# A change to a kernel

A Trainium2 kernel in raw Bass. Each change is traced through the code before it is run; then its result is given, and at the end why.

## The inputs

From the reference program:

~~~python
kernel_name = 'mk_flamingo_gated_d2_seqx_r2_f53e9f'
~~~

The reference program's inputs, by name, type and shape:

~~~text
x: float32 [8, 512, 512]
ctx_1024: float32 [8, 120, 512]
mask_BxS2_ik0: int32 [8, 120]
g_xattn: float32 [2]
g_ffn: float32 [2]
L0_xattn_W_q: float32 [512, 512]
L0_xattn_W_k: float32 [512, 512]
L0_xattn_W_v: float32 [512, 512]
L0_xattn_W_o: float32 [512, 512]
L0_ffn_Wc: float32 [512, 32, 4]
L0_ffn_bc: float32 [32, 4]
L0_ffn_W1: float32 [32, 4, 512, 32]
L0_ffn_b1: float32 [32, 4, 32]
L0_ffn_W2: float32 [32, 4, 512, 32]
L0_ffn_b2: float32 [32, 4, 512]
L1_xattn_Wq: float32 [512, 512]
L1_xattn_bq: float32 [512]
L1_xattn_Wk: float32 [512, 512]
L1_xattn_bk: float32 [512]
L1_xattn_Wv: float32 [512, 512]
L1_xattn_bv: float32 [512]
L1_xattn_Wo: float32 [512, 512]
L1_xattn_bo: float32 [512]
L1_ffn_W_r: float32 [512, 512]
L1_ffn_W_k: float32 [512, 512]
L1_ffn_W_v: float32 [512, 512]
L1_ffn_mu_r: float32 [512]
L1_ffn_mu_k: float32 [512]
~~~

## The kernel

This version passes the check below. Parts that the changes do not touch are left out, as marked.

~~~python
from collections import namedtuple
from contextlib import ExitStack
import concourse.bass as bass
import numpy as np
from concourse import mybir
ALU = mybir.AluOpType
ACT = mybir.ActivationFunctionType
AX = mybir.AxisListType
F32 = mybir.dt.float32
F32R = mybir.dt.float32r
I32 = mybir.dt.int32
P = 128
# ... lines 13 to 15 left out
C = D // P
# ... lines 17 to 30 left out
def f(ap):
    return ap.bitcast(F32)
# ... lines 33 to 48 left out
             ("a1_x", (X_SPAN, 8 * KB), "f_dif"), ("a1_x", (2 * X_SPAN, 8 * KB), "f_xmkh"),
             ("a1_xth", (-32, 16 * KB + 32), "f_xt f_xmkl"), ("a1_qh", (0, 8 * KB), "f_xmrh"),
             ("a1_ql", (0, 8 * KB), "f_xmrl"), ("a1_bc", (0, 16 * KB), "f_wh2 f_wl2"),
             ("a1_woh", (0, 16 * KB), "f_kh f_kl"), ("a1_ath", (0, 8 * KB), "f_th"), ("a1_atl", (0, 8 * KB), "f_ka f_kk"),
             ("a1_pvs", (0, 4 * KB), "f_tmp"), ("e_b1", (0, 400), "f_mu f_gate f_stats f_mv f_mark f_ve f_rstd")]
HALF = B // 2
Engines = namedtuple("Engines", "sync gpsimd scalar vector tensor")
LN_STEPS = 4
QUERIES_AFTER = {23: (0, 1), 24: (2,), 26: (3,)}
MAXIMA_AFTER = {n: ((n - 24) // 2, (0, 1) if n % 2 == 0 else (2, 3)) for n in range(24, 32)}
MERGE_AT, WEIGHT_AT, NORM_AT, QUERIES_AT, ROWS_AT = 41, 43, 45, (47, 49, 51, 53), 58
MAXIMA_AT = {49 + n: (n // 2, (0, 1) if n % 2 == 0 else (2, 3)) for n in range(8)}
Ahead = namedtuple("Ahead", "load_weights load_first load_keys load_second load_output_weight constants first_norm query_weights_high query_weights_low first_norm_high "
                            "first_norm_low begin_act begin_dve begin_pe")
Begun = namedtuple("Begun", "load_ahead gather emptied evict_act evict_dve on_act chosen")
Behind = namedtuple("Behind", "load act dve pe")
Front = namedtuple("Front", "cleared half_written written groups_read spare_banks banks")
Prepared = namedtuple("Prepared", "load_x load_weight load_constants high_parts low_parts tanh_gate power first_token "
                                  "mixes_low transposed mixes_high stats_first variance_first norm_first mixes_first transposes banks_back")
class Place:
    def __init__(self, nc, start, end):
        self.nc, self.here, self.end, self.at = nc, start, end, {}
    def __call__(self, name, shape, dt=F32):
        at = -(-self.here // 32) * 32
        self.here = at + 4 * int(np.prod(shape[1:]))
        assert self.here <= self.end, (name, self.here - self.end)
        self.at[name] = at
        return self.nc.alloc_sbuf_tensor_at(name, shape, dt, offset=at)
    def over(self, name, shape, other, dt=F32):
        return self.nc.alloc_sbuf_tensor_at(name, shape, dt, offset=self.at[other])
class Steps:
    def __init__(self, eng, sem, base=0):
        self.eng, self.sem, self.base, self.n = eng, sem, base, 0
    def count(self, ins):
        ins.then_inc(self.sem, 1)
        self.n += 1
    def link(self, ins):
        self.count(ins)
        self.eng.wait_ge(self.sem, self.base + self.n)
class Semaphores:
    def __init__(self, nc):
        self.nc, self.held = nc, []
    def __call__(self, name):
        self.held.append(self.nc.alloc_semaphore(name=name))
        return self.held[-1]
    def passed(self, first, last):
        old = self.held[first:last]
        numbers = [s.num for s in old]
        assert numbers == list(range(numbers[0], numbers[-1] + 1))
        del self.held[first:last]
        for s in old:
            self.nc.release_semaphore(s)
        return range(numbers[0], numbers[-1] + 1)
def three_passes(pe, out, lhs, rhs, ready=None, begun=False):
    for c in range(C):
        if ready is not None:
            ready(c)
        (ah, al), (bh, bl) = lhs(c), rhs(c)
        pe.matmul(out, ah, bh, start=(c == 0 and not begun), stop=False)
        pe.matmul(out, ah, bl, start=False, stop=False)
        last = pe.matmul(out, al, bh, start=False, stop=(c == C - 1))
    return last
def keys_and_values(nc, sb, sem, bank, ctx_t, weights, biases, mask, mask_t, x, kh_d, kl_d, v_d, norms_d, following):
    N = B * S2
    HALF = N // 2
    NB, NK, NV, NX = 4, 3, 4, 2
    NORMS = 3
    w_hl = [(sb(f"kv_wh{i}", [P, C, D], F32R), sb(f"kv_wl{i}", [P, C, D], F32R)) for i in range(3)]
    wh, wl = [a for a, _ in w_hl], [a for _, a in w_hl]
    raw = [sb.over(f"kv_raw{i}", [P, C, D], f"kv_wl{i}") for i in range(3)]
    ch, cl, craw = sb("kv_ch", [P, C, N], F32R), sb("kv_cl", [P, C, N], F32R), sb("kv_craw", [P, C, N])
    held, dropped = sb("kv_held", [P, N]), sb("kv_dropped", [P, N])
    fill = held
    kh, kl = sb("kv_kh", [P, NK, HALF], F32R), sb("kv_kl", [P, NK, HALF], F32R)
    vo = sb("kv_vo", [S2, NV, D + 1])
    bk, bv, bv_hl, low_row = sb("kv_bk", [P, C]), sb("kv_bv", [2, D]), sb("kv_bv_hl", [2, D], F32R), sb("kv_low_row", [2, 1])
    one, ones = sb("kv_one", [2, S2]), sb("kv_ones", [2, S2], F32R)
    mcol_i, vm = sb("kv_mcol_i", [S2, B], I32), sb("kv_vm", [S2, B])
    share, empty, mean = sb("kv_share", [P, B]), sb("kv_empty", [P, B]), sb("kv_mean", [P, C, B])
    stats, mv, mark = sb("kv_stats", [P, NT, 6]), sb("kv_mv", [P, NT, 2]), sb("kv_mark", [P, 1])
# ... lines 129 to 135 stand in the diff
    k_st, v_st = [sem(f"kv_k_st{i}") for i in range(NK)], [sem(f"kv_v_st{i}") for i in range(NV)]
    mask_in, held_done, vm_done, bv_done = sem("kv_mask_in"), sem("kv_held_done"), sem("kv_vm_done"), sem("kv_bv_done")
    filled, new_hi, new_lo = (sem("kv_" + s) for s in ("filled", "new_hi", "new_lo"))
    x_in, norm_st = [sem(f"kv_x_in{i}") for i in range(NX)], [sem(f"kv_norm_st{i}") for i in range(3)]
# ... lines 140 to 146 stand in the diff
    QUERY_WEIGHT, QUERY_WEIGHT_LOW, BIAS, NORMED_LATER = 18, 21, 8, 25
    def sync(sp):
        def load_w(i):
            sp.dma_start(raw[SLOT[i]][:, :, :], weights[i].rearrange("(c p) n -> p c n", p=P)).then_inc(w_in[i], 16)
        def load_x(j):
            sp.dma_start(xb[:, j % NX], x[j].rearrange("(t p) d -> p t d", p=P)).then_inc(x_in[j % NX], 16)
        def store_norm(j):
# ... lines 154 to 160 stand in the diff
            sp.dma_start(kl_d[lay][rows, cols], f(kl[:, n % NK, :])).then_inc(k_st[n % NK], 16)
        def store_v(lay, u):
            n = 8 * lay + u
# ... lines 164 to 171 stand in the diff
        sp.dma_start(mcol_i[:, :], mask_t).then_inc(mask_in, 16)
        load_x(1)
        sp.dma_start(bk[:, :], biases[0]).then_inc(bias_in, 16)
        sp.dma_start(bv[:, :], biases[1].partition_broadcast(2)).then_inc(bias_in, 16)
        load_w(3)
        for n, (lay, kind, u) in enumerate(units):
            if n == 8:
                for b in range(NB):
                    sp.wait_ge(full[b], 2)
                load_w(2)
            if kind == "v":
                store_v(lay, u)
            else:
                store_k(lay, u)
            if n and n % 4 == 0 and n // 4 <= NORMS:
                store_norm(n // 4 - 1)
            if n % 4 == 2 and n // 4 + NX < NORMS:
                sp.wait_ge(ve_done, n // 4 + 1)
                load_x(n // 4 + NX)
            if n == 9:
                sp.wait_ge(norm_st[0], 16)
                sp.wait_ge(held_done, 1)
                following.load_first(sp)
            if n == 12:
                following.load_weights(sp)
            if n == 17:
                for b in range(NK):
                    sp.wait_ge(k_st[b], 32 * len(range(b, 8, NK)))
                sp.wait_ge(v_st[0], 16)
                following.load_keys(sp)
            if n == 23:
                for stored in norm_st[1:3]:
                    sp.wait_ge(stored, 16)
                following.load_second(sp)
        sp.wait_ge(full[(len(units) - 1) % NB], len(units) // NB)
        following.load_output_weight(sp)
        for i in range(NK):
            sp.wait_ge(k_st[i], 32 * len(range(i, 16, NK)))
        for i in range(NV):
            sp.wait_ge(v_st[i], 16 * 16 // NV)
        sp.wait_ge(norm_st[2], 16 * (NORMS - 2))
    def gpsimd(pool):
        steps = Steps(pool, pchain)
        pool.memset(mhalf[:, :], -0.5)
        pool.memset(vo[:, :, D:D + 1], 1.0)
        pool.memset(one[:, :], 1.0)
        steps.link(pool.memset(low_row[:, :], 0.0))
        steps.link(pool.affine_select(out=low_row[:, :], in_=low_row[:, :], compare_op=ALU.not_equal, fill=-1.0, base=-1,
                                      pattern=[[0, 1]], channel_multiplier=1))
        pool.drain().then_inc(const, 1)
        for n in range(len(units)):
            following.constants(pool, n)
            if n == NORMED_LATER:
                following.first_norm(pool, 1, range(C))
            if n % 4 == 1 and n // 4 < NORMS:
                j = n // 4
                pool.wait_ge(ve_done, j + 1)
                pool.tensor_tensor(norms[:, j, 1, :], ve[:, :], mhalf[:, :], ALU.pow).then_inc(rstd_done, 1)
    def scalar(act):
        def high_parts(i):
            act.wait_ge(w_in[i], 16)
# ... lines 233 to 241 stand in the diff
                high_parts(SPLITS[n])
            if n == QUERY_WEIGHT:
                following.query_weights_high(act)
            if kind == "v" and lay:
                act.wait_ge(full[n % NB], n // NB + 1)
                act.wait_ge(vm_done, 1)
                act.wait_ge(v_st[k], 16 * ((8 + u) // NV))
                act.activation(vo[:, k, D:D + 1], vm[:, u:u + 1], ACT.Copy)
                act.activation(vo[:, k, 0:D], bank[n % NB][0:S2, :], ACT.Copy, scale=vm[:, u:u + 1]).then_inc(v_done, 1)
            else:
                act.wait_ge(full[n % NB], n // NB + 1)
                if kind == "v":
                    if u >= NV:
                        act.wait_ge(v_st[k], 16 * (u // NV))
                    act.wait_ge(const, 1)
                    act.activation(vo[:, k, 0:D], bank[n % NB][0:S2, :], ACT.Copy).then_inc(v_done, 1)
                else:
                    if lay or u >= NK:
                        act.wait_ge(k_st[k], 32 * ((8 * lay + u) // NK))
                    act.activation(kh[:, k, :], bank[n % NB][:, 0:HALF], ACT.Identity,
                                   bias=bk[:, u // 2:u // 2 + 1] if lay else 0.0).then_inc(k_hi, 1)
            if n in NORMED_HIGH:
                following.first_norm_high(act, 0, NORMED_HIGH[n])
            if n == RENEW:
                act.wait_ge(full[n % NB], n // NB + 1)
                for c in range(C):
                    act.wait_ge(filled, c + 1)
                    act.activation(ch[:, c], craw[:, c], ACT.Copy).then_inc(new_hi, 1)
            following.begin_act(act, n)
    def vector(dve):
        steps = Steps(dve, chain)
        def low_parts(hi, lo, whole, count):
            for c in range(C):
                dve.wait_ge(hi_done, count + c + 1)
                dve.tensor_tensor(lo[:, c], whole[:, c], f(hi[:, c]), ALU.subtract).then_inc(lo_done, 1)
        def mask_tables():
            dve.wait_ge(mask_in, 32)
            dve.tensor_scalar(dropped[:, :], mask_i[:, :], 0.0, None, ALU.is_equal)
            steps.link(dve.tensor_scalar(held[:, :], mask_i[:, :], 0.0, None, ALU.not_equal))
            steps.link(dve.tensor_reduce(share[:, :], held[:, :].rearrange("p (b s) -> p b s", s=S2), AX.X, ALU.add))
            dve.tensor_scalar(empty[:, :], share[:, :], 0.0, None, ALU.is_equal)
            steps.link(dve.tensor_scalar(share[:, :], share[:, :], 1.0, None, ALU.max))
            steps.link(dve.reciprocal(share[:, :], share[:, :]))
            dve.drain().then_inc(held_done, 1)
            steps.link(dve.tensor_scalar(vm[:, :], mcol_i[:, :], 0.0, None, ALU.not_equal))
            steps.link(dve.tensor_tensor(vm[:, :], vm[:, :], empty[0:S2, :], ALU.max))
            dve.drain().then_inc(vm_done, 1)
        def norm(j):
            dve.wait_ge(x_in[j % NX], 16 * (j // NX + 1))
            dve.wait_ge(const, 1)
            steps.count(dve.memset(mark[:, :], 0.0))
            for t in range(NT):
                ins = dve.bn_stats(stats[:, t, :], xb[:, j % NX, t, :])
            steps.link(ins)
            steps.count(dve.memset(mark[:, :], 0.0))
            for t in range(NT):
                ins = dve.bn_aggr(mv[:, t, :], stats[:, t, :])
            steps.link(ins)
            if j:
                dve.wait_ge(rstd_done, j)
# ... lines 302 to 308 stand in the diff
                i = SPLITS[n]
                low_parts(wh[SLOT[i]], wl[SLOT[i]], raw[SLOT[i]], C * TURN_OF[i])
            if n == MASKS:
                mask_tables()
            src = bank[n % NB]
            if kind == "k":
                dve.wait_ge(k_hi, 8 * lay + u + 1)
                if lay or u >= NK:
                    dve.wait_ge(k_st[k], 32 * ((8 * lay + u) // NK))
                if lay:
                    dve.scalar_tensor_tensor(out=kl[:, k, :], in0=src[:, 0:HALF], scalar=bk[:, u // 2:u // 2 + 1],
                                             in1=f(kh[:, k, :]), op0=ALU.add, op1=ALU.subtract).then_inc(k_lo, 1)
                else:
                    dve.tensor_tensor(kl[:, k, :], src[:, 0:HALF], f(kh[:, k, :]), ALU.subtract).then_inc(k_lo, 1)
            if n == BIAS:
                dve.wait_ge(bias_in, 32)
                dve.wait_ge(const, 1)
                dve.tensor_copy(ones[:, :], one[:, :])
                steps.link(dve.tensor_copy(bv_hl[:, :], bv[:, :]))
                dve.scalar_tensor_tensor(out=bv_hl[:, :], in0=f(bv_hl[:, :]), scalar=low_row[:, 0:1], in1=bv[:, :],
                                         op0=ALU.mult, op1=ALU.add).then_inc(bv_done, 1)
            if n in KEPT:
                for c in KEPT[n]:
                    ins = dve.tensor_tensor(craw[:, c], craw[:, c], held[:, :], ALU.mult)
                steps.link(ins)
            if n in MEANS:
                for c in MEANS[n]:
                    ins = dve.tensor_reduce(mean[:, c], craw[:, c].rearrange("p (b s) -> p b s", s=S2), AX.X, ALU.add)
                steps.link(ins)
                of = slice(MEANS[n][0], MEANS[n][-1] + 1)
                steps.link(dve.tensor_tensor(mean[:, of], mean[:, of],
                                             share[:, :].unsqueeze(1).broadcast_to([P, len(MEANS[n]), B]), ALU.mult))
            if n in FILLS:
                c = FILLS[n]
                by_batch = lambda a: a.rearrange("p (b s) -> p b s", s=S2)
                if c:
                    dve.wait_ge(filled, c)
                steps.link(dve.tensor_tensor(by_batch(fill[:, :]), by_batch(dropped[:, :]),
                                             mean[:, c].unsqueeze(2).broadcast_to([P, B, S2]), ALU.mult))
                dve.tensor_tensor(craw[:, c], craw[:, c], fill[:, :], ALU.add).then_inc(filled, 1)
            if n in NORMED:
                following.first_norm(dve, 0, NORMED[n])
            if n in NORMED_LOW:
                following.first_norm_low(dve, 0, NORMED_LOW[n])
            if n == QUERY_WEIGHT_LOW:
                following.query_weights_low(dve)
            if n % 4 == 1 and n // 4 < NORMS:
                norm(n // 4)
            if n == RENEW:
                for c in range(C):
                    dve.wait_ge(new_hi, c + 1)
                    dve.tensor_tensor(cl[:, c], craw[:, c], f(ch[:, c]), ALU.subtract).then_inc(new_lo, 1)
            following.begin_dve(dve, n)
    def tensor(pe):
# ... lines 363 to 376 stand in the diff
                elif lay and not u:
                    ready = lambda c: pe.wait_ge(new_lo, c + 1)
                last = three_passes(
                    pe, bank[n % NB][:, 0:HALF],
                    lambda c: (wh[s][:, c, m * P:(m + 1) * P], wl[s][:, c, m * P:(m + 1) * P]),
                    lambda c: (ch[:, c, cols], cl[:, c, cols]), ready)
            else:
                cols = slice(u * S2, (u + 1) * S2)
                if lay:
                    pe.wait_ge(bv_done, 1)
                    pe.matmul(bank[n % NB][0:S2, :], ones[:, :], bv_hl[:, :], start=True, stop=False)
                last = three_passes(pe, bank[n % NB][0:S2, :],
                                    lambda c: (ch[:, c, cols], cl[:, c, cols]),
                                    lambda c: (wh[s][:, c, :], wl[s][:, c, :]), begun=lay == 1)
            last.then_inc(full[n % NB], 1)
            following.begin_pe(pe, n)
    def banks_read(pe):
        pe.wait_ge(k_lo, 16)
    return Engines(sync, gpsimd, scalar, vector, tensor), banks_read
class Tiles:
    def __init__(self, nc, before, rooms):
        self.nc, self.rooms, self.places = nc, rooms, {}
        self.before = {name: at for place in before for name, at in place.at.items()}
    @property
    def at(self):
        return {name: at for place in self.places.values() for name, at in place.at.items()}
    def __call__(self, name, shape, dt=F32):
        for of, (skip, size), names in self.rooms:
            if name in names.split():
                if (of, skip) not in self.places:
                    start = self.before[of] + skip
                    self.places[of, skip] = Place(self.nc, start, start + size)
                return self.places[of, skip](name, shape, dt)
    def over(self, name, shape, other, dt=F32):
        return self.nc.alloc_sbuf_tensor_at(name, shape, dt, offset=self.at[other])
class Uses:
    def __init__(self, before, turn, last, after=(), first=None):
        self.before, self.turn, self.last, self.after = before, turn, last, after
        self.first = turn if first is None else first
    def n(self, i, kind, k):
        known = i is None or isinstance(i, int)
        names = {None: self.before, 0: self.first, B - 1: self.last, B: self.after}.get(i, self.turn) \
            if known else self.turn
        at = [x for x, name in enumerate(names) if name == kind][k]
        if i is None:
            return at
        at += len(self.before)
        if known and i == 0:
            return at
        if known and i == B:
            return at + len(self.first) + len(self.turn) * (B - 2) + len(self.last)
        return i * len(self.turn) + (at + len(self.first) - len(self.turn))
def attention(nc, lay, io, early, late, sem, eight, after, front=None, turned_place=None):
    route, merge = lay == 0, lay == 1
    if route:
        S = Uses(["score"], ["score"] * 3 + ["bc"] + ["max"] * C + ["score"], ["score"] * 3 + ["bc"])
        V = Uses(["q"] * 2, ["pv"] * C + ["q"] * 2 + ["o"] * 2, ["pv"] * C + ["o"] * 2)
        W = Uses(["q"] * 2, ["ln2"] * 2 + ["q"] * 2 + ["o"] * 2, ["ln2"] * 2 + ["o"] * 2, ["ln2"] * 2,
                 ["q"] * 2 + ["o"] * 2)
        TB = Uses(["max"] * 8 + ["mt"], ["ln2"] * 2 + ["logits", "chosen", "mt"], ["ln2"] * 2 + ["logits", "chosen"],
                  ["ln2"] * 2 + ["logits", "chosen"], ["mt"])
    else:
        S = Uses(["score"], ["score"] * 3 + ["ln1", "bc"] + ["max"] * C + ["score"],
                 ["score"] * 3 + ["bc"])
        V = Uses(["ln1"] + ["q"] * 2, ["pv"] * C + ["q"] * 2 + ["o"] * 2, ["pv"] * C + ["o"] * 2)
        W = Uses(["merge"] * 2 + ["ln1"] + ["q"] * 2, ["merge"] * 2 + ["q"] * 2 + ["o"] * 2, ["o"] * 2)
        TB = Uses(["merge"] * 2 + ["ln1"] + ["max"] * 8 + ["mt"], ["merge"] * 2 + ["mt"], [])
    M = Uses(([] if route else ["ln1"]) + ["max"] * 8, ["sum"], ["sum"])
    XS = 3 if merge else 5
    TQ = T // 4
    WV = (("w", W), ("v", V))
    TW = (("t", TB), ("w", W))
    MT = (("m", M), ("t", TB))
    FOUR = (*TW, ("v", V), ("m", M))
    n_ = lambda s: f"a{lay}_{s}"
    shapes = dict(
        wqh=([P, C, D], F32R), wql=([P, C, D], F32R), woh=([P, C, D], F32R), wol=([P, C, D], F32R),
        kl=([P, C, S2], F32R), mpick=([P, C, S2], F32R), kbd=([P, C, HJ * S2], F32R), vals=([S2, D + 1], F32),
        pick=([S2, H, DK], F32), bc=([P, C, P], F32R), mx=([P, NT, HJ, DK], F32), ident=([P, P], F32),
        mhalf=([P, NT], F32), gate=([P, 2], F32), part=([P, 1], F32), stats=([P, NT, 6], F32), mv=([P, NT, 2], F32),
# ... lines 457 to 502 left out
    w_in = [sem(n_(f"w_in{i}")) for i in range(3)]
# ... lines 504 to 537 left out
    def load_x(sp, j, sem_=x_in):
# ... lines 539 to 542 left out
    def load_keys(sp, j):
        cols = bass.ds(j * S2, S2)
        src = io["kh"].rearrange("(c j p) s -> j p c s", p=DK, j=HJ)
        for a in range(HJ):
            sp.dma_start(f(kbd[a * DK:(a + 1) * DK, :, a * S2:(a + 1) * S2]), src[a][:, :, cols])\
              .then_inc(kbd_in, 16)
        sp.dma_start(f(kl[:, :, :]), rows(io["kl"])[:, :, cols]).then_inc(k_in, 16)
    def load_v(sp, j):
        sp.dma_start(v[:, :], io["v"][bass.ds(j * S2, S2), :]).then_inc(v_in, 16)
    def load_experts(sp, j, t):
        of = 0 if isinstance(j, int) and j < HALF else 1
        src = io["rp"][of].rearrange("u (c j a t) s d -> (u c) s j t a d", c=2, a=GT, t=NT)
        for a in range(GT):
            sp.dma_start(rp[:, t, a:a + 1], src[:, :, bass.ds(j - HALF * of, 1), t, a]).then_inc(rp_in[t], 16)
    def load_perm(sp, j):
        sp.dma_start(f(permb[:, :]), io["perm"][:, bass.ds(j * T, T)]).then_inc(permb_in, 16)
    def load_query_weight(sp):
        sp.dma_start(raw_q[:, :, :], rows(io["wq"])).then_inc(w_in[0], 16)
    def load_output_weight(sp):
        sp.dma_start(raw_o[:, :, :], rows(io["wo"])).then_inc(w_in[1], 16)
# ... lines 563 to 565 left out
    def load_weights(sp):
        load_query_weight(sp)
        sp.dma_start(raw_c[:, :, :], rows(io["wc"])).then_inc(w_in[2], 16)
# ... lines 569 to 635 left out
    def query_weights_high(act):
        act.wait_ge(w_in[0], 16)
        for c in range(C):
            act.activation(wqh[:, c], raw_q[:, c], ACT.Copy).then_inc(w_hi[0], 1)
        if route:
            act.wait_ge(w_in[2], 16)
            act.activation(wch[:, :, :], raw_c[:, :, :], ACT.Copy).then_inc(e_hi, 1)
    def query_weights_low(dve):
        low_parts(dve, 0)
        dve.wait_ge(e_hi, 1)
        dve.tensor_tensor(wcl[:, :, :], raw_c[:, :, :], f(wch[:, :, :]), ALU.subtract).then_inc(e_lo, 1)
    def output_weights_high(act):
        act.wait_ge(w_in[1], 16)
        for c in range(C):
            act.activation(woh[:, c], raw_o[:, c], ACT.Copy).then_inc(w_hi[1], 1)
    def low_parts(eng, i):
        hi, lo, raw = ((wqh, wql, raw_q), (woh, wol, raw_o))[i]
        for c in range(C):
            eng.wait_ge(w_hi[i], c + 1)
            eng.tensor_tensor(lo[:, c], raw[:, c], f(hi[:, c]), ALU.subtract).then_inc(w_lo[i], 1)
    def first_norm(pool, j, cs):
# ... lines 657 to 659 left out
        for c in cs:
            pool.wait_ge(xr_in, 32 * (j + 1))
            pool.tensor_tensor(of(c), of(c), mean, ALU.subtract).then_inc(centred, 1)
# ... lines 663 to 665 left out
    def first_norm_high(act, j, cs=range(C)):
        for c in cs:
            act.wait_ge(scaled, C * j + c + 1)
            act.activation(xth[:, c], xr[:, c], ACT.Copy).then_inc(xt_hi, 1)
    def first_norm_low(dve, j, cs=range(C)):
        for c in cs:
            dve.wait_ge(xt_hi, C * j + c + 1)
            dve.tensor_tensor(xtl[:, c], xr[:, c], f(xth[:, c]), ALU.subtract).then_inc(xt_lo, 1)
# ... lines 674 to 682 left out
    def load_behind(sp, u):
# ... lines 684 to 686 left out
        if u == 7:
            load_perm(sp, 0)
            sp.dma_start(b2[:, :], io["b2"]).then_inc(w_in[2], 16)
# ... lines 690 to 816 left out
    def gpsimd(pool):
        if merge:
            constants(pool, 0)
        else:
            low_parts(pool, 1)
# ... lines 822 to 847 left out
        def turn(i):
# ... lines 849 to 866 left out
            if merge and first_turn(i):
                low_parts(pool, 1)
            for q in range(C):
                pool.wait_ge(a_hi, C * i + q + 1)
                pool.tensor_tensor(quarter(atl, q), quarter(pvs, q), f(quarter(ath, q)), ALU.subtract).then_inc(a_lo, 1)
# ... lines 872 to 877 left out
            if merge and last:
                after[0].low_parts(pool, 0)
# ... lines 880 to 886 left out
    def scalar(act, step_of=None):
        def turned_high(i, cs):
            for c in cs:
                k, use = turned(i, c)
                act.wait_ge(full[k], use + 1)
                act.activation(xth[:, c], bank[k][:, :], ACT.Copy).then_inc(xt_hi, 1)
        def second_norm(i, cs):
            for c in cs:
                k, uses = TW[c % 2]
                act.wait_ge(full[k], uses.n(i, "ln2", c // 2) + 1)
                act.activation(ath[:, c], bank[k][:, :], ACT.Copy).then_inc(yt_hi, 1)
# ... lines 898 to 903 left out
        def negated_max(i):
            act.wait_ge(full["t"], TB.n(i, "mt", 0) + 1)
            act.activation(mt[:, :], bank["t"][:, :], ACT.Copy, scale=-1.0).then_inc(free["t"], 1)
        def choices_out(i):
# ... lines 908 to 911 left out
            act.activation(after[0].chosen[:, (i - 1) * NT:i * NT] if at_once else chosen[:, :, :],
                           bank["t"][:, :].rearrange("p (t e) -> p t e", t=NT), ACT.Copy).then_inc(free["t"], 1)
# ... lines 914 to 925 left out
        def turn(i):
# ... lines 927 to 934 left out
            def values(g):
                act.wait_ge(full["v"], V.n(i, "pv", g) + 1)
                act.activation(pvs[:, g], bank["v"][:, :], ACT.Copy).then_inc(free["v"], 1)
# ... lines 938 to 974 left out
            for q in range(C):
                act.wait_ge(free[f"s{q}"], S.n(i, "bc", 0) + 1)
                act.activation(quarter(ath, q), quarter(pvs, q), ACT.Copy).then_inc(a_hi, 1)
# ... lines 978 to 997 left out
        def behind(act, p):
            if p == 20:
                act.wait_ge(front.cleared, 1)
            if p == 22:
                act.wait_ge(w_in[2], 16)
                act.activation(b2h[:, :], b2[:, :], ACT.Copy).then_inc(e_hi, 1)
# ... lines 1004 to 1024 left out
    def vector(dve, step_of=None):
# ... lines 1026 to 1060 left out
        def apply(x, count, to=xn):
# ... lines 1062 to 1064 left out
            for t in range(NT):
                dve.tensor_scalar(to[:, t, :], x[:, t, :], mv[:, t, 0:1], rstd[:, t:t + 1],
                                  ALU.subtract, ALU.mult).then_inc(normed, 1)
# ... lines 1068 to 1077 left out
        def turned_low(i, j, cs):
            for c in cs:
                k, _ = turned(i, c)
                dve.wait_ge(xt_hi, C * j + c + 1)
                dve.tensor_tensor(xtl[:, c], bank[k][:, :], f(xth[:, c]), ALU.subtract)\
                   .then_inc(free[k], 1)
        def second_norm(i, cs):
            for c in cs:
                k = TW[c % 2][0]
                dve.wait_ge(yt_hi, C * (i - 1) + c + 1)
                dve.tensor_tensor(atl[:, c], bank[k][:, :], f(ath[:, c]), ALU.subtract).then_inc(free[k], 1)
        def queries(j, ms):
            for m in ms:
# ... lines 1091 to 1093 left out
                if merge:
                    ins = dve.scalar_tensor_tensor(out=dst, in0=src, scalar=bq[:, m:m + 1], in1=f(qh[:, m]),
                                                   op0=ALU.add, op1=ALU.subtract)
                else:
                    ins = dve.tensor_tensor(dst, src, f(qh[:, m]), ALU.subtract)
# ... lines 1099 to 1120 left out
        def behind(dve, p):
            if p == 20:
                dve.wait_ge(front.cleared, 1)
            if p == 26:
# ... lines 1125 to 1130 left out
                dve.tensor_tensor(b2l[:, :], b2[:, :], f(b2h[:, :]), ALU.subtract).then_inc(e_lo, 1)
                dve.wait_ge(gated, 1)
            if p == MERGE_AT:
# ... lines 1134 to 1138 left out
                low_parts(dve, 0)
# ... lines 1140 to 1167 left out
        def turn(i):
# ... lines 1169 to 1224 left out
            for t in range(NT):
# ... lines 1226 to 1245 left out
                if merge and last:
                    after[0].mixes_first(dve, 1, (t,))
                    after[0].low_parts(dve, 1, (t,))
# ... lines 1249 to 1258 left out
    def tensor(pe, banks_read=None, step_of=None):
# ... lines 1260 to 1288 left out
        def queries(i, m):
            k, uses = WV[m % 2]
            pe.wait_ge(free[k], uses.n(i, "q", m // 2))
            cols = slice(m * P, (m + 1) * P)
            three_passes(pe, bank[k][:, :], lambda c: (wqh[:, c, cols], wql[:, c, cols]),
# ... lines 1294 to 1311 left out
        def scores(i, j, g):
# ... lines 1313 to 1319 left out
            for n, rhs in enumerate((qh[:, g], ql[:, g], qh[:, g], mt[:, :])):
                if g == 0 and n == 3:
                    pe.wait_ge(free["t"], TB.n(i, "mt", 0) + 1)
                for b in range(HJ):
                    at = slice(b * DK, (b + 1) * DK)
# ... lines 1325 to 1328 left out
        def merge_tile(i, j, t):
# ... lines 1330 to 1333 left out
            out, cols = bank[k], slice(t * P, (t + 1) * P)
# ... lines 1335 to 1337 left out
            else:
                pe.matmul(out[:, :], permb[:, cols], b2h[:, :], start=True, stop=False, skip_group_check=True)
                pe.matmul(out[:, :], permb[:, cols], b2l[:, :], start=False, stop=False, skip_group_check=True)
# ... lines 1341 to 1401 left out
        def turn(i):
# ... lines 1403 to 1425 left out
            def spread():
# ... lines 1427 to 1429 left out
                for g in range(C):
                    for q in range(C):
                        at = slice(q * DK, (q + 1) * DK)
# ... lines 1433 to 1492 left out
            for t in range(NT):
# ... lines 1494 to 1505 left out
                out, cols = bank[k][:, :], slice(t * P, (t + 1) * P)
                pe.wait_ge(a_lo, C * i + t + 1)
                for m in range(C):
                    pe.matmul(out, ath[:, m, cols], woh[:, m, :], start=(m == 0), stop=False)
                    pe.matmul(out, ath[:, m, cols], wol[:, m, :], start=False, stop=False)
                    ins = pe.matmul(out, atl[:, m, cols], woh[:, m, :], start=False, stop=(m == C - 1))
# ... lines 1512 to 1542 left out
def experts(nc, sb, sem, eight, io, behind):
# ... lines 1544 to 1595 left out
    def load_choices(sp, q):
        tiles = slice(q * XQ, (q + 1) * XQ)
# ... lines 1598 to 1605 left out
    def load_ahead(sp, part):
# ... lines 1607 to 1613 left out
        elif part == 1:
            tiles = slice(NTILE - 2 * NT, NTILE - NT)
# ... lines 1616 to 1649 left out
    def gathered(c, s, a):
        b, _ = use(SETS * c + s, a)
        ts = slice(TS * a, TS * (a + 1))
# ... lines 1653 to 1657 left out
    def evict_act(act, c, s, banks):
        block_read(act, c, s)
        for a in banks:
# ... lines 1661 to 1663 left out
            act.activation(dst, src, ACT.Copy).then_inc(g_free[b], 1)
# ... lines 1665 to 1671 left out
    def scalar(act):
        def results(p):
# ... lines 1674 to 1676 left out
            for q in range(2):
                if result_on_act(p, q):
                    b, n = result_bank(p, q)
                    act.wait_ge(g_full[b], n + 1)
                    act.activation(slot(u)[:, 2 * (p % 2) + q], gbank[b][:, :], ACT.Copy).then_inc(g_free[b], 1)
# ... lines 1682 to 1730 left out
    def gather(pe, c, s, tokens=None):
# ... lines 1732 to 1738 left out
        for t in range(TS):
            for a in range(4):
                rows = slice(a * G, (a + 1) * G)
# ... lines 1742 to 1747 left out
    def tensor(pe):
# ... lines 1749 to 1763 left out
        def results(p):
# ... lines 1765 to 1772 left out
            for a in range(EJ):
                rows, (q, c) = slice(a * EF, (a + 1) * EF), divmod(a, 2)
# ... lines 1775 to 1814 left out
def feed_forward(nc, tile, sem, eight, ident, mhalf, io):
# ... lines 1816 to 1840 left out
    w_in, c_in, x_in, x_st = [sem(f"f_w_in{i}") for i in range(3)], sem("f_c_in"), sem("f_x_in"), sem("f_x_st")
# ... lines 1842 to 1850 left out
    def load_weight(sp, i):
        sp.dma_start(raws[i][:, :, :], io["w"][i].rearrange("(c p) n -> p c n", p=P)).then_inc(w_in[i], 16)
# ... lines 1853 to 1856 left out
    def high_parts(act, i):
        act.wait_ge(w_in[i], 16)
        for c in range(C):
            act.activation(wh[i][:, c], raws[i][:, c], ACT.Copy).then_inc(w_hi[i], 1)
    def low_parts(eng, i, chunks=range(C)):
        for c in chunks:
            eng.wait_ge(w_hi[i], c + 1)
            eng.tensor_tensor(wl[i][:, c], raws[i][:, c], f(wh[i][:, c]), ALU.subtract).then_inc(w_lo[i], 1)
# ... lines 1865 to 1876 left out
    def mixes_low(pool, j, a):
        for c in range(C):
            pool.wait_ge(mix_hi[a], C * j + c + 1)
            pool.tensor_tensor(xm[a][1][:, c], mix[:, a, c % 2], f(xm[a][0][:, c]), ALU.subtract)\
                .then_inc(mix_lo[a], 1)
    def transposed(act, i, chunks=range(C)):
        for c in chunks:
            k, use = turned(i, c)
            act.wait_ge(full[k], use + 1)
            act.activation(xt[:, c, 1:T + 1], bank[k][:, :], ACT.Copy).then_inc(free[k], 1)
    def mixes_high(act, j, a, chunks=range(C)):
        for c in chunks:
            act.wait_ge(mixed[a], C * j + c + 1)
            act.activation(xm[a][0][:, c], mix[:, a, c % 2], ACT.Copy).then_inc(mix_hi[a], 1)
# ... lines 1891 to 1901 left out
    def normalise(dve, x, j):
        dve.wait_ge(rstd_done, j + 1)
        for t in range(NT):
            dve.tensor_scalar(xn[:, t, :], x[:, t, :], mv[:, t, 0:1], rstd[:, t:t + 1], ALU.subtract, ALU.mult)\
               .then_inc(xn_done, 1)
    def mixes(dve, steps, i, j, a, chunks=range(C)):
        for c in chunks:
            if a == 0:
                k, use = turned(i, c)
                dve.wait_ge(free[k], use + 1)
                steps.link(dve.tensor_tensor(dif[:, c], xt[:, c, 1:T + 1], xt[:, c, 0:T], ALU.subtract))
# ... lines 1913 to 2001 left out
    def vector(dve):
# ... lines 2003 to 2006 left out
        def turn(i):
# ... lines 2008 to 2013 left out
            for m in range(C):
                dve.wait_ge(k_hi, C * i + m + 1)
                dve.wait_ge(squared, C * i + m + 1)
                dve.tensor_tensor(kl[:, m], kk[:, m % 2], f(kh[:, m]), ALU.subtract).then_inc(k_lo, 1)
            if not last_turn(i):
                mixes(dve, steps, i, i + 1, 0)
                if isinstance(i, int) and i == 0:
                    low_parts(dve, 2)
# ... lines 2022 to 2040 left out
    def tensor(pe, banks_read):
        pe.wait_ge(w_lo[0], C)
        def turn(i):
            pe.wait_ge(mix_lo[0], C * (i + 1))
            for m in range(C):
                cols = slice(m * P, (m + 1) * P)
                pe.wait_ge(free[f"f_k{m % 2}"], 2 * i + m // 2)
                three_passes(pe, bank[f"f_k{m % 2}"][:, :], lambda c: (wh[0][:, c, cols], wl[0][:, c, cols]),
# ... lines 2049 to 2054 left out
            for t in range(NT):
                cols = slice(t * P, (t + 1) * P)
                pe.wait_ge(free[f"f_r{t % 2}"], 2 * i + t // 2)
                three_passes(pe, bank[f"f_r{t % 2}"][:, :], lambda c: (xm[1][0][:, c, cols], xm[1][1][:, c, cols]),
# ... lines 2059 to 2061 left out
            for t in range(NT):
                cols = slice(t * P, (t + 1) * P)
                pe.wait_ge(free[f"f_v{t % 2}"], out_use(i, t))
                three_passes(pe, bank[f"f_v{t % 2}"][:, :], lambda c: (kh[:, c, cols], kl[:, c, cols]),
# ... lines 2066 to 2069 left out
    return Engines(sync, gpsimd, scalar, vector, tensor), \
        Prepared(load_x, load_weight, load_constants, high_parts, low_parts, tanh_gate, power, first_token, mixes_low,
                 transposed, mixes_high, stats_first, variance_first, norm_first, mixes_first, transposes, banks_back)
def build(nc, a, out):
    def dram(name, shape, dt=F32):
        return nc.dram_tensor(name, shape, dt).ap()
    N = B * S2
# ... lines 2077 to 2091 left out
    with ExitStack() as ctx:
        eight = [ctx.enter_context(nc.psum_tensor(f"b{i}", [P, 512], F32)) for i in range(8)]
        sem = Semaphores(nc)
# ... lines 2095 to 2104 left out
        kv, banks_read = keys_and_values(nc, Place(nc, split, top), sem, eight, a["ctx_t"],
# ... lines 2106 to 2152 left out
def kernel(**inputs):
# ... lines 2154 to 2159 left out
    arrays = dict(
        x=g["x"], x_t=g["x"].transpose(0, 2, 1), ctx_t=g["ctx_1024"].reshape(B * S2, D).T, mask=g["mask_BxS2_ik0"], mask_t=g["mask_BxS2_ik0"].T,
# ... lines 2162 to 2182 left out
~~~

## The check

Each version is built for the chip and then run in the instruction-level simulator with its race detector on. The run must end, and the outputs must be finite and agree with the reference within bounds. A version can fail by a data race, a semaphore race, a deadlock, NaN or inf, wrong values, a read of memory that it has not written, or a refusal by the build. The simulator fills memory that was never written with NaN and refuses most reads of bytes that still belong to an earlier tile.

## Change 1, to the kernel above

~~~diff
--- before.py
+++ after.py
@@ -129,7 +129,7 @@
     ve, mhalf, norms = sb("kv_ve", [P, NT]), sb("kv_mhalf", [P, NT]), sb("kv_norms", [P, B, 2, NT])
     xb, mask_i = sb("kv_xb", [P, NX, NT, D]), sb("kv_mask_i", [P, N], I32)
     full = [sem(f"kv_full{i}") for i in range(NB)]
-    ctx_in, bias_in = [sem(f"kv_ctx_in{c}") for c in range(C)], sem("kv_bias_in")
+    ctx_in, bias_in = [[sem(f"kv_ctx{h}_in{c}") for c in range(C)] for h in range(2)], sem("kv_bias_in")
     w_in = [sem(f"kv_w_in{i}") for i in range(4)]
     hi_done, lo_done = sem("kv_hi_done"), sem("kv_lo_done")
     k_hi, k_lo, v_done = sem("kv_k_hi"), sem("kv_k_lo"), sem("kv_v_done")
@@ -140,7 +140,9 @@
     const, ve_done, rstd_done = (sem("kv_" + s) for s in ("const", "ve_done", "rstd_done"))
     chain, pchain = sem("kv_chain"), sem("kv_pchain")
     units = [(lay, kind, u) for lay, kind in ((0, "k"), (0, "v"), (1, "v"), (1, "k")) for u in range(8)]
-    SLOT, TURN_OF = (2, 1, 2, 0), (0, 2, 4, 3)
+    SLOT, TURN_OF = (2, 1, 2, 0), (0, 3, 5, 4)
+    tile_of = lambda lay, u: (u // 2, u % 2) if lay else (u % C, u // C)
+    of_half = lambda h: slice(h * HALF, (h + 1) * HALF)
     SPLITS, MASKS = {3: 1, 10: 3, 20: 2}, 6
     KEPT, MEANS, FILLS, RENEW = {7: (0, 1), 8: (2, 3)}, {9: (0, 1), 11: (2, 3)}, {12: 0, 13: 1, 14: 2, 15: 3}, 23
     NORMED, NORMED_HIGH, NORMED_LOW = {16: (0, 1), 18: (2, 3)}, {18: (0, 1), 19: (2, 3)}, {19: (0, 1), 20: (2, 3)}
@@ -154,7 +156,7 @@
             sp.wait_ge(rstd_done, j + 1)
             sp.dma_start(norms_d[j], norms[:, j]).then_inc(norm_st[min(j, 2)], 16)
         def store_k(lay, u):
-            n, m, half = 8 * lay + u, u // 2, u % 2
+            n, (m, half) = 8 * lay + u, tile_of(lay, u)
             rows, cols = slice(m * P, (m + 1) * P), slice(half * HALF, (half + 1) * HALF)
             sp.wait_ge(k_lo, n + 1)
             sp.dma_start(kh_d[lay][rows, cols], f(kh[:, n % NK, :])).then_inc(k_st[n % NK], 16)
@@ -164,8 +166,12 @@
             sp.wait_ge(v_done, n + 1)
             sp.dma_start(v_d[lay][u * S2:(u + 1) * S2, :], vo[:, n % NV, :]).then_inc(v_st[n % NV], 16)
         load_w(0)
-        for c in range(C):
-            sp.dma_start(craw[:, c], ctx_t.rearrange("(c p) n -> p c n", p=P)[:, c]).then_inc(ctx_in[c], 16)
+        for h in range(2):
+            if h:
+                sp.wait_ge(w_in[0], 16)
+            for c in range(C):
+                sp.dma_start(craw[:, c, of_half(h)], ctx_t.rearrange("(c p) n -> p c n", p=P)[:, c, of_half(h)])\
+                  .then_inc(ctx_in[h][c], 16)
         load_w(1)
         load_x(0)
         sp.dma_start(mask_i[:, :], mask.rearrange("b s -> (b s)").partition_broadcast(P)).then_inc(mask_in, 16)
@@ -233,9 +239,10 @@
             for c in range(C):
                 act.activation(wh[SLOT[i]][:, c], raw[SLOT[i]][:, c], ACT.Copy).then_inc(hi_done, 1)
         high_parts(0)
-        for c in range(C):
-            act.wait_ge(ctx_in[c], 16)
-            act.activation(ch[:, c], craw[:, c], ACT.Copy).then_inc(hi_done, 1)
+        for h in range(2):
+            for c in range(C):
+                act.wait_ge(ctx_in[h][c], 16)
+                act.activation(ch[:, c, of_half(h)], craw[:, c, of_half(h)], ACT.Copy).then_inc(hi_done, 1)
         for n, (lay, kind, u) in enumerate(units):
             k = (8 * lay + u) % (NK if kind == "k" else NV)
             if n in SPLITS:
@@ -302,7 +309,11 @@
             dve.tensor_scalar(norms[:, j, 0, :], mv[:, :, 0], 1.0, None, ALU.mult)
             dve.tensor_scalar(ve[:, :], mv[:, :, 1], EPS, None, ALU.add).then_inc(ve_done, 1)
         low_parts(wh[SLOT[0]], wl[SLOT[0]], raw[SLOT[0]], 0)
-        low_parts(ch, cl, craw, C)
+        for h in range(2):
+            for c in range(C):
+                dve.wait_ge(hi_done, C * (h + 1) + c + 1)
+                dve.tensor_tensor(cl[:, c, of_half(h)], craw[:, c, of_half(h)], f(ch[:, c, of_half(h)]), ALU.subtract)\
+                   .then_inc(lo_done, 1)
         for n, (lay, kind, u) in enumerate(units):
             k = (8 * lay + u) % (NK if kind == "k" else NV)
             if n in SPLITS:
@@ -363,14 +374,14 @@
         for n, (lay, kind, u) in enumerate(units):
             i = 2 * lay + (kind == "v")
             if n:
-                pe.wait_ge(lo_done, C * (TURN_OF[i] + 1 if i else 2))
+                pe.wait_ge(lo_done, C * (TURN_OF[i] + 1 if i else 2 + tile_of(lay, u)[1]))
             if n >= NB:
                 was, of, k = units[n - NB]
                 pe.wait_ge(v_done if of == "v" else k_lo, 8 * was + k + 1)
             s = SLOT[i]
             if kind == "k":
-                m, half = u // 2, u % 2
-                cols = slice(half * HALF, (half + 1) * HALF)
+                m, half = tile_of(lay, u)
+                cols = of_half(half)
                 ready = None
                 if not n:
                     ready = lambda c: pe.wait_ge(lo_done, C + c + 1)
~~~

### Trace

1. The hunks in order.
 - `ctx_in` becomes two lists of C semaphores, `kv_ctx{h}_in{c}`, four more than before.
 - `TURN_OF` goes from (0, 2, 4, 3) to (0, 3, 5, 4); `tile_of` and `of_half` are new.
 - `store_k` takes its `m, half` from `tile_of`.
 - The context load splits into two halves of `craw`, with an SP wait on `w_in[0]` before the second.
 - ACT rounds `ch` by halves, incrementing `hi_done`.
 - DVE makes `cl` by halves, incrementing `lo_done`.
 - PE waits for `lo_done` by half and takes its tile from `tile_of`.

2. Sizes. Each layer's eight K units cover C row blocks times two halves, so C = 4. `HALF` inside `keys_and_values` is N // 2, the local name. `of_half(0)` is 0:HALF and `of_half(1)` is HALF:N, together exactly the N columns of `craw`, `ch` and `cl`. The lambda is defined after `HALF`, and the sync, scalar, vector and tensor functions close over it.

3. Does the SP wait lock the queue? `load_w(0)` is issued first on SP and increments `w_in[0]` by 16 with nothing before it. Then come four half-0 loads, then `sp.wait_ge(w_in[0], 16)`, then four half-1 loads. That DMA needs no other engine, so the wait ends. ACT waits for the same value, and `w_in[0]` has one increment source: weight 2 has its own `w_in[2]`, though it shares slot 2. Each `ctx_in[h][c]` gets exactly one DMA of 16, waited at 16, so two DMAs never mix in one count.

4. `hi_done` by hand. Weight 0 gives 1..4. Half 0 gives 5..8 and half 1 gives 9..12. At n = 3 ACT splits weight 1: 13..16. At n = 10 weight 3: 17..20. At n = 20 weight 2: 21..24. DVE waits: `low_parts(..., 0)` for 1..4; the new loop for `C * (h + 1) + c + 1`, which is 5..8 and then 9..12. Weight 1 uses C * 3 = 12 and waits 13..16; weight 3 uses 16 and waits 17..20; weight 2 uses 20 and waits 21..24. Each wait names precisely the piece it then reads.

5. `lo_done` on PE. DVE increments in the same order: 1..4, 5..8, 9..12, 13..16, 17..20, 21..24. The conditional parses as `(TURN_OF[i] + 1) if i else (2 + tile_of(lay, u)[1])`.
 - n = 0: `ready(c)` waits for C + c + 1 = 5..8, before touching chunk c of half 0; weight 0's low part is covered by 4.
 - n = 1..3: `tile_of(0, u)` = (u, 0), so the wait is 8: half 0 whole.
 - n = 4..7: (u - 4, 1), so the wait is 12: both halves.
 - n = 8 (lay 0 "v", i = 1): 4 * 4 = 16.
 - n = 16 (i = 3): 4 * 5 = 20.
 - n = 24 (i = 2): 4 * 6 = 24.
 V units read columns of either half and all come after 12. No unit is ahead of its operand.

6. Could PE at n = 1..3 race with ACT and DVE still writing `ch` and `cl` half 1? PE's moving operand is `ch[:, c, cols]` with cols 0:HALF, the writers are in HALF:N of each chunk. The bytes are disjoint in every chunk, since the slice is on the innermost dimension.

7. Does the start deadlock? ACT finishes half 1's four copies before its first eviction at n = 0. Those copies wait only for `ctx_in[1][c]`, which needs only weight 0's DMA. DVE's half-1 work waits for `hi_done` 12, from ACT alone. PE fills banks 0..3 in units 0..3, and unit 4 needs `k_lo` 1, which follows after ACT's `k_hi` and DVE's subtraction. Neither of these depends on unit 4, so the chain opens.

8. Layer 0 tile order. Is the same tile computed and stored? PE: `m, half = tile_of(0, u)` = (u % 4, u // 4), weights columns m * P, context half `half`. `store_k` uses the same function and writes rows m and columns half. Over u = 0..7 the pairs are (0..3, 0) and (0..3, 1), all eight once. Evictions read `bank[n % NB][:, 0:HALF]` without regard to m, and the bias is 0.0 in layer 0 (`if lay else 0.0`). For layer 1 `tile_of` returns (u // 2, u % 2), which agrees with `bk[:, u // 2:u // 2 + 1]` on both ACT and DVE. Right pairing throughout.

9. Buffer reuse. `load_w(2)` overwrites slot 2 after `full[b] >= 2` for all four banks, i.e. units 0..7 done; the reorder stays inside those eight. `following.load_keys` at n = 17 waits for all layer 0 `k_st` counts, 32 * len(range(b, 8, 3)) = 96, 96, 64; each slot still gets two 16s per store, so the tile order does not matter.

10. `craw` in place: `KEPT[7]` on DVE overwrites chunks 0 and 1 in full width. ACT's reads ended by `hi_done` 12, which DVE awaited; the DMAs precede ACT's reads. The half-1 load cannot land afterwards. DVE's own earlier `cl` reads come before it, and the `steps.link` waits in `mask_tables` at n = 6, between the two, prove them complete. `RENEW` at n = 23 rewrites `ch` after ACT waits for `full[n % NB]` of unit 23, past every V unit, unchanged.

11. Operands. The half slices are contiguous fp32 rows on 128 partitions, outer size 128 on both sides of the DMA; the Trainium skill's DMA page gives k = 16 there and a wait for 16 as complete. ACT and DVE operands are SBUF, same partitions, f32r outputs as before. No SBUF growth.

12. Semaphores. Four more are held. The skill overview gives 256 per core. The total, and the calls of `passed(first, last)` in the build, are in left-out lines; a hard-coded index there could shift. The printed lines show nothing to decide it, so it remains only a risk.

13. Weighing. No count, slice or order disagrees in the printed code. The riskiest new access is PE's read of half 0 while half 1 is being produced, together with the first half-1 read at n = 4; it is closed by `pe.wait_ge(lo_done, C * (... 2 + tile_of(lay, u)[1]))`, 12 for that unit. The remaining doubt is the unseen semaphore accounting. The forecast is a pass.

Verdict before the run: it passes the check (chance of passing: 88 in 100).

### Result

The version passed the check. It also gave the right result on a Trainium2 chip.

## Why change 1 passed

A near version failed with a semaphore race:

~~~text
SemaphoreRace: Activation (I-2174) waits for semaphore $206 kv_ctx_in0 >= 16, which can be met by SP (I-225) (incremented it to 16) and also by SP (I-230) (incremented it to 32): on hardware the wait may pass after either.
~~~

From that version to this one:

~~~diff
--- before.py
+++ after.py
@@ -130,5 +130,5 @@
     xb, mask_i = sb("kv_xb", [P, NX, NT, D]), sb("kv_mask_i", [P, N], I32)
     full = [sem(f"kv_full{i}") for i in range(NB)]
-    ctx_in, bias_in = [sem(f"kv_ctx_in{c}") for c in range(C)], sem("kv_bias_in")
+    ctx_in, bias_in = [[sem(f"kv_ctx{h}_in{c}") for c in range(C)] for h in range(2)], sem("kv_bias_in")
     w_in = [sem(f"kv_w_in{i}") for i in range(4)]
     hi_done, lo_done = sem("kv_hi_done"), sem("kv_lo_done")
@@ -172,5 +172,5 @@
             for c in range(C):
                 sp.dma_start(craw[:, c, of_half(h)], ctx_t.rearrange("(c p) n -> p c n", p=P)[:, c, of_half(h)])\
-                  .then_inc(ctx_in[c], 16)
+                  .then_inc(ctx_in[h][c], 16)
         load_w(1)
         load_x(0)
@@ -242,5 +242,5 @@
         for h in range(2):
             for c in range(C):
-                act.wait_ge(ctx_in[c], 16 * (h + 1))
+                act.wait_ge(ctx_in[h][c], 16)
                 act.activation(ch[:, c, of_half(h)], craw[:, c, of_half(h)], ACT.Copy).then_inc(hi_done, 1)
         for n, (lay, kind, u) in enumerate(units):
~~~

Each chunk of `craw` now arrives by two SP DMAs, one per half. The easiest break is ACT copying a half while the count it waits for comes partly from the other DMA. The SP wait between the halves is `sp.wait_ge(w_in[0], 16)`. It proves that weight 0 landed and says nothing about the half-0 context DMAs.

What keeps it right is one semaphore per half and chunk: `.then_inc(ctx_in[h][c], 16)` meets `act.wait_ge(ctx_in[h][c], 16)`, and each semaphore gets exactly one increment of 16.

The near version used `ctx_in[c]` for both halves. The message shows the result for chunk 0: the wait for `kv_ctx_in0 >= 16` can be met by SP I-225 (to 16) and also by I-230 (to 32). They are the half-0 and half-1 loads of chunk 0, the only two DMAs that increment `ctx_in[0]`; the four instruction ids between them fit the half-0 loads of chunks 1 to 3 and the one wait.

The rule comes from the message and from the Trainium skill's DMA page: two DMAs in flight on one semaphore can fill each other's count, since each engine posts its own increment. The near version on a chip is not run.

The trace in hindsight. Step 3 decided it: each `ctx_in[h][c]` "gets exactly one DMA of 16, waited at 16, so two DMAs never mix in one count". That is the near version's fault, excluded by the right line. Step 13 ranked a different access, PE's read by halves, as riskiest; its count of 12 for unit 4 recounts correctly. The `hi_done` and `lo_done` totals of 24, the PE waits 8, 12, 16, 20, 24 and the `k_st` counts 96, 96, 64 also recount. Step 12 rested on left-out lines for the semaphore total and the `passed(first, last)` calls; the result settles that doubt for the four added semaphores.

To carry over. When one DMA is split into several that may be in flight together, check that each has its own semaphore, or that each wait on a shared one counts all their increments, or that the increments a wait does not count are ordered after that wait or after those it counts, as by a wait on the earlier one's full count before the later is issued; a wait on some other DMA between them does not by itself give that order.
